# A change to a kernel

A Trainium2 kernel in raw Bass. Each change is traced through the code before it is run; then its result is given, and at the end why.

## The reference

~~~python
import numpy as np
import jax
import jax.numpy as jnp
def _softmax(x, axis=-1):
    return jax.nn.softmax(x, axis=axis)
def _gelu(x):
    return jax.nn.gelu(x, approximate=True)
def _silu(x):
    return jax.nn.silu(x)
def _sigmoid(x):
    return jax.nn.sigmoid(x)
def _layernorm(x, axis=-1, eps=1e-05):
    m = jnp.mean(x, axis=axis, keepdims=True)
    v = jnp.var(x, axis=axis, keepdims=True)
    return (x - m) / jnp.sqrt(v + eps)
def _scatter_add(tgt, idx, src, axis=0):
    return tgt.at[idx].add(src)
def _segment_sum(src, seg, n):
    return jax.ops.segment_sum(src, seg, n)
kernel_name = 'mk_adj_ffn_d1_adj_r2_cdc6bc'
def setup_inputs(seed: int=0):
    np.random.seed(seed)
    _w = jnp.asarray
    def _rec_inputs():
        import jax
        import jax.numpy as jnp
        _gk = jax.random.key(seed)
        x = -0.0005207 + 1.001 * jax.random.normal(jax.random.fold_in(_gk, 1), (8, 1024, 128), jnp.float32)
        _a = jax.random.bernoulli(jax.random.fold_in(_gk, 2), 0.00390625, (1024, 1024))
        _a = jnp.logical_or(_a, jnp.swapaxes(_a, -1, -2))
        _a = jnp.logical_or(_a, jnp.eye(1024, dtype=bool))
        adj = _a.astype(jnp.int32)
        return (x, adj)
    x, adj = _rec_inputs()
    def _L0_gnn_setup():
        import jax, jax.numpy as jnp
        import numpy as np
        import math
        CHUNK = 128
        NUM_HEADS = 4
        EPS = 1e-05
        key = jax.random.key(seed)
        ks = jax.random.split(key, 12)
        B, N, F = (4, 1024, 128)
        x = jax.random.normal(ks[0], (B, N, F), dtype=jnp.float32)
        adj_matrix = jax.random.randint(ks[1], (N, N), 0, 2, dtype=jnp.int32)
        s = 1.0 / math.sqrt(F)
        Wq = jax.random.normal(ks[2], (F, F), dtype=jnp.float32) * s
        bq = jnp.zeros((F,), dtype=jnp.float32)
        Wk = jax.random.normal(ks[3], (F, F), dtype=jnp.float32) * s
        bk = jnp.zeros((F,), dtype=jnp.float32)
        Wv = jax.random.normal(ks[4], (F, F), dtype=jnp.float32) * s
        bv = jnp.zeros((F,), dtype=jnp.float32)
        Wo = jax.random.normal(ks[5], (F, F), dtype=jnp.float32) * s
        bo = jnp.zeros((F,), dtype=jnp.float32)
        gamma = jnp.ones((F,), dtype=jnp.float32)
        beta = jnp.zeros((F,), dtype=jnp.float32)
        return {'x': x, 'adj_matrix': adj_matrix, 'Wq': Wq, 'bq': bq, 'Wk': Wk, 'bk': bk, 'Wv': Wv, 'bv': bv, 'Wo': Wo, 'bo': bo, 'gamma': gamma, 'beta': beta}
    _L0_gnn_all = _L0_gnn_setup()
    _L0_gnn_in = {k: v for k, v in _L0_gnn_all.items() if k in ('Wq', 'bq', 'Wk', 'bk', 'Wv', 'bv', 'Wo', 'bo', 'gamma', 'beta')}
    del _L0_gnn_all
    def _L0_ffn_setup():
        import jax, jax.numpy as jnp
        import numpy as np
        B, T, D, H, E = (16, 2048, 128, 256, 8)
        key = jax.random.key(seed)
        ks = jax.random.split(key, 5)
        x = jax.random.normal(ks[0], (B, T, D), dtype=jnp.float32)
        gate_w = jax.random.normal(ks[1], (D, E), dtype=jnp.float32) * 0.02
        gate_b = jnp.zeros((E,), dtype=jnp.float32)
        W1 = jax.random.normal(ks[2], (E, D, H), dtype=jnp.float32) * 0.02
        b1 = jnp.zeros((E, H), dtype=jnp.float32)
        W2 = jax.random.normal(ks[3], (E, H, D), dtype=jnp.float32) * 0.02
        b2 = jnp.zeros((E, D), dtype=jnp.float32)
        return {'x': x, 'gate_w': gate_w, 'gate_b': gate_b, 'W1': W1, 'b1': b1, 'W2': W2, 'b2': b2}
    _L0_ffn_all = _L0_ffn_setup()
    _L0_ffn_in = {k: v for k, v in _L0_ffn_all.items() if k in ('gate_w', 'gate_b', 'W1', 'b1', 'W2', 'b2')}
    del _L0_ffn_all
    return {'x': x, 'adj': adj, 'L0_gnn_Wq': _L0_gnn_in['Wq'], 'L0_gnn_bq': _L0_gnn_in['bq'], 'L0_gnn_Wk': _L0_gnn_in['Wk'], 'L0_gnn_bk': _L0_gnn_in['bk'], 'L0_gnn_Wv': _L0_gnn_in['Wv'], 'L0_gnn_bv': _L0_gnn_in['bv'], 'L0_gnn_Wo': _L0_gnn_in['Wo'], 'L0_gnn_bo': _L0_gnn_in['bo'], 'L0_gnn_gamma': _L0_gnn_in['gamma'], 'L0_gnn_beta': _L0_gnn_in['beta'], 'L0_ffn_gate_w': _L0_ffn_in['gate_w'], 'L0_ffn_gate_b': _L0_ffn_in['gate_b'], 'L0_ffn_W1': _L0_ffn_in['W1'], 'L0_ffn_b1': _L0_ffn_in['b1'], 'L0_ffn_W2': _L0_ffn_in['W2'], 'L0_ffn_b2': _L0_ffn_in['b2']}
def reference(x, adj, L0_gnn_Wq, L0_gnn_bq, L0_gnn_Wk, L0_gnn_bk, L0_gnn_Wv, L0_gnn_bv, L0_gnn_Wo, L0_gnn_bo, L0_gnn_gamma, L0_gnn_beta, L0_ffn_gate_w, L0_ffn_gate_b, L0_ffn_W1, L0_ffn_b1, L0_ffn_W2, L0_ffn_b2):
    import jax
    import jax.numpy as jnp
    def _L0_gnn_ref(x, adj_matrix, Wq, bq, Wk, bk, Wv, bv, Wo, bo, gamma, beta):
        import jax, jax.numpy as jnp
        import numpy as np
        import math
        CHUNK = 128
        NUM_HEADS = 4
        EPS = 1e-05
        B, N, Fin = x.shape
        H = NUM_HEADS
        Dout = Wq.shape[0]
        Dh = Dout // H
        Nc = N // CHUNK
        q = (x @ Wq.T + bq).reshape(B, N, H, Dh).transpose(0, 2, 1, 3)
        k = (x @ Wk.T + bk).reshape(B, N, H, Dh).transpose(0, 2, 1, 3)
        v = (x @ Wv.T + bv).reshape(B, N, H, Dh).transpose(0, 2, 1, 3)
        kc = k.reshape(B, H, Nc, CHUNK, Dh)
        vc = v.reshape(B, H, Nc, CHUNK, Dh)
        scores = jnp.einsum('bhnd,bhjcd->bhnjc', q, kc) / jnp.sqrt(jnp.asarray(Dh, dtype=q.dtype))
        scores = jnp.clip(scores, -10.0, 10.0)
        mask = adj_matrix.reshape(N, Nc, CHUNK)[None, None]
        scores = jnp.where(mask == 0, jnp.asarray(-10.0, scores.dtype), scores)
        attn = jax.nn.softmax(scores, axis=-1)
        ctx = jnp.einsum('bhnjc,bhjcd->bhnd', attn, vc)
        ctx = ctx.transpose(0, 2, 1, 3).reshape(B, N, Dout)
        out = ctx @ Wo.T + bo
        out = out + x
        mu = jnp.mean(out, axis=-1, keepdims=True)
        var = jnp.mean(jnp.square(out - mu), axis=-1, keepdims=True)
        out = (out - mu) * jax.lax.rsqrt(var + EPS) * gamma + beta
        return out
    def _L0_ffn_ref(x, gate_w, gate_b, W1, b1, W2, b2):
        import jax, jax.numpy as jnp
        import numpy as np
        B, T, D, H, E = (16, 2048, 128, 256, 8)
        Bb, Tt, Dd = x.shape
        Ee = gate_w.shape[1]
        xf = x.reshape(-1, Dd)
        N = xf.shape[0]
        logits = xf @ gate_w + gate_b
        probs = jax.nn.softmax(logits, axis=-1)
        top2_vals, top2_idx = jax.lax.top_k(probs, 2)
        cw = jnp.zeros((N, Ee), dtype=xf.dtype).at[jnp.arange(N)[:, None], top2_idx].add(top2_vals)
        def step(acc, params):
            w1, bb1, w2, bb2, we = params
            h = jax.nn.gelu(xf @ w1 + bb1, approximate=False)
            y = h @ w2 + bb2
            return (acc + we[:, None] * y, None)
        out, _ = jax.lax.scan(step, jnp.zeros_like(xf), (W1, b1, W2, b2, cw.T))
        return out.reshape(Bb, Tt, Dd)
    x = x + _L0_gnn_ref(_layernorm(x, axis=-1), adj, L0_gnn_Wq, L0_gnn_bq, L0_gnn_Wk, L0_gnn_bk, L0_gnn_Wv, L0_gnn_bv, L0_gnn_Wo, L0_gnn_bo, L0_gnn_gamma, L0_gnn_beta)
    x = x + _L0_ffn_ref(_layernorm(x, axis=-1), L0_ffn_gate_w, L0_ffn_gate_b, L0_ffn_W1, L0_ffn_b1, L0_ffn_W2, L0_ffn_b2)
    return x
_drawn_inputs = setup_inputs
def setup_inputs(seed=0):
    import zlib
    import numpy as np
    out = dict(_drawn_inputs(seed))
    spreads = {'L0_gnn_bq': (0.0, 0.573),
     'L0_gnn_bk': (0.0, 0.8),
     'L0_gnn_bv': (0.0, 0.1),
     'L0_gnn_bo': (0.0, 0.332),
     'L0_gnn_gamma': (1.0, 0.2),
     'L0_gnn_beta': (0.0, 0.1),
     'L0_ffn_gate_b': (0.0, 0.798),
     'L0_ffn_b1': (0.0, 0.8),
     'L0_ffn_b2': (0.0, 0.603)}
    factors = {'L0_ffn_gate_w': 4.645, 'L0_ffn_W1': 8.0, 'L0_ffn_W2': 8.0}
    for name, (base, spread) in spreads.items():
        noise = np.random.default_rng([zlib.crc32(name.encode()), seed]).standard_normal(out[name].shape)
        drawn = base * np.exp(spread * noise) if base else spread * noise
        out[name] = jnp.asarray(drawn.astype(out[name].dtype))
    for name, factor in factors.items():
        out[name] = (out[name] * factor).astype(out[name].dtype)
    return out
~~~

## The kernel

This version passes the check below. Parts that the changes do not touch are left out, as marked.

~~~python
from contextlib import ExitStack
import concourse.bass as bass
from concourse import mybir
ALU = mybir.AluOpType
ACT = mybir.ActivationFunctionType
AX = mybir.AxisListType
F32 = mybir.dt.float32
F16 = mybir.dt.float16
BF16 = mybir.dt.bfloat16
I32 = mybir.dt.int32
U32 = mybir.dt.uint32
P = 128
# ... lines 13 to 17 left out
NEWTON = 3
STAT_STEPS = 7 + 3 * NEWTON
def gnn_moe(nc, x, adj, Wq, bq, Wk, bk, Wv, bv, Wo, bo, gamma, beta, gate_w, gate_b, W1, b1, W2, b2, out):
    NB, N, D = x.shape
    T = N // P
    HEADS, DH = 4, 32
    E, _, HID = W1.shape
    KH = HID // P
    HALF = N // 2
# ... lines 27 to 37 stand in the diff
    ROW = D + 5
    RSTD, SHIFT, SHARES, TOKEN = D, D + 1, D + 2, D + 4
    BLOCKS = NB * N // P + PAIRS - 1
    SET = 2 * T
    GATED = (range(0, 1), range(1, 3), range(3, 5), range(5, 7), range(7, 8))
    SETS = len(GATED)
    AHEAD = 8
    assert D == P and HEADS * DH == D and N == 1024 and HALF == 512 and KH == 2 and E == 8
    QSCALE = float(DH) ** -0.5
    SCORE = QKSCALE * QKSCALE
    ctx = ExitStack()
    with ctx:
        def sb(name, shape, dt):
            return ctx.enter_context(nc.sbuf_tensor(name, shape, dt))
        def sem(name):
            return ctx.enter_context(nc.semaphore(name))
        ident = sb("ident", [P, P], F32)
        identb = sb("identb", [P, P], BF16)
# ... lines 56 to 64 left out
        bo_parts = sb("bo_parts", [1, 2, P], F16)
        bo_sum = sb("bo_sum", [1, P], F32)
        ones_row = sb("ones_row", [1, P], F16)
        unscale = sb("unscale", [2, P], F16)
        bv_total = sb("bv_total", [P, 1], F32)
        wqkv_hi = sb("wqkv_hi", [P, 3, P], F16)
        wqkv_lo = sb("wqkv_lo", [P, 3, P], F16)
# ... lines 72 to 77 left out
        ctx_sb = sb("ctx_sb", [P, RING, HALF], F32)
        adj_raw = [x1[:, NB - 4 + t, 0:N].bitcast(I32) for t in range(4)] + \
            [ctx_sb[:, 2 * t:2 * t + 2, :].rearrange("p r n -> p (r n)").bitcast(I32) for t in range(T - 4)]
        xn = sb("xn", [P, 3, T, P], F32)
        xT_hi = sb("xT_hi", [P, 2, HALF], F16)
        xT_lo = sb("xT_lo", [P, 2, HALF], F16)
        qk_hi = sb("qk_hi", [P, 4, HALF], F16)
        qk_lo = sb("qk_lo", [P, 4, HALF], F16)
        stack_mem = sb("stack_mem", [P, 2 * HEADS * N + 2 * T * P], F32)
# ... lines 87 to 93 stand in the diff
        def prob_at(s, u):
            r = s % 4
            part = w_mem[2 * r + u][:, :] if r < 2 else prob_ring[:, (2 * (r - 2) + u) * 2 * HALF:(2 * (r - 2) + u + 1) * 2 * HALF]
            return part.rearrange("p (h n) -> p h n", h=2)
# ... lines 98 to 105 stand in the diff
        vec_raw = ctxT[0:E * KH + 3, 0, 0:P]
        res = sb("res", [P, 2, TH, P], F32)
        wqkvo_raw = res[:, 0, :, :]
        stats = sb("stats", [P, 4 * T, 6], F32)
        mean, shift, msq, var_e, rstd = [
            sb(name, [P, NB * T], F32) for name in ("mean", "shift", "msq", "var_e", "rstd")]
        shift2 = sb("shift2", [P, 2, TH], F32)
        stats2 = sb("stats2", [P, TH, 6], F32)
        moments2 = sb("moments2", [P, 2, TH, 2], F32)
# ... lines 115 to 118 left out
        def take(*dims):
# ... lines 120 to 122 left out
            first = sum(taken)
# ... lines 124 to 140 left out
        region, before, amount, offset, start, column, steps = [take(1) for _ in range(7)]
# ... lines 142 to 147 left out
        valid_rows = take(P)[0:1, :].bitcast(F16).rearrange("p (c n) -> p c n", c=2)
# ... lines 149 to 153 left out
        b2_split = xn[0:E, 0, 1, :].bitcast(F16).rearrange("p (i d) -> p i d", i=2)
        b2_ring = ctxT[0:2, :, :].rearrange("p a n -> p (a n)").bitcast(F16).rearrange("p (r n) -> p r n", r=AHEAD)
        blk = ctx_sb[:, :, :].rearrange("p r n -> p (r n)")[:, 0:AHEAD * ROW].rearrange("p (r c) -> p r c", c=ROW)
        blk_x2 = ctx_sb[:, :, :].rearrange("p r n -> p (r n)")[:, AHEAD * ROW:AHEAD * (ROW + P)].rearrange("p (r d) -> p r d", r=AHEAD)
# ... lines 158 to 163 left out
        score_ps = ctx.enter_context(nc.psum_tensor("score_ps", [P, 4, HALF], F32))
        sum_ps = ctx.enter_context(nc.psum_tensor("sum_ps", [P, 2, HALF], F32))
        side_ps = ctx.enter_context(nc.psum_tensor("side_ps", [P, 2, HALF], F32))
        den_ps = side_ps[:, 1, 0:HALF // 2]
        qk_dram = nc.dram_tensor("qk_dram", (4, P, N), F16, kind="Internal").ap()
        b2_dram = nc.dram_tensor("b2_dram", (2, E * E, 2 * P), F16, kind="Internal").ap()
# ... lines 170 to 174 left out
        consts_ready = sem("consts_ready")
# ... lines 176 to 206 left out
        den_added = sem("den_added")
        ctx_copied = sem("ctx_copied")
        rinv_ready = sem("rinv_ready")
        rspread_ready = sem("rspread_ready")
        scaled_ready = sem("scaled_ready")
        chunk_added = sem("chunk_added")
        tail_step = sem("tail_step")
# ... lines 214 to 252 left out
        rows_begun = sem("rows_begun")
        blk_turned = sem("blk_turned")
        blk_hi_ready = sem("blk_hi_ready")
        blk_lo_ready = sem("blk_lo_ready")
        z_done = sem("z_done")
        gelu_done = sem("gelu_done")
        y_done = sem("y_done")
        half_done = sem("half_done")
        target_ready = sem("target_ready")
# ... lines 262 to 268 stand in the diff
        BATCHES = (range(0, 1), range(1, NB - 4), range(NB - 4, NB))
        def wait(eng, s, value):
            if not isinstance(value, int) or value > 0:
                eng.wait_ge(s, value)
        def batches(body):
            for b in range(NB):
                body(b)
        out_rows = out.rearrange("b n d -> (b n) d")
        def from_all(v, b, t):
# ... lines 278 to 280 left out
        def x1_rows(first, end=None):
# ... lines 282 to 285 left out
        def _(sp):
# ... lines 287 to 295 left out
                sp.dma_start(vec_raw[E * KH + i:E * KH + i + 1, :], v.rearrange("(o d) -> o d", o=1)).then_inc(w_loaded, 16)
            load_x(1)
            adj_v = adj.rearrange("(t p) k -> p t k", t=T)
            for t in range(T):
                sp.dma_start(adj_raw[t], adj_v[:, t, :]).then_inc(adj_loaded[t], 16)
            for i, v in enumerate((bo, gamma, beta)):
                sp.dma_start(rows_bc[:, i, :], v.partition_broadcast(P)).then_inc(rows_loaded, 16)
            sp.dma_start(gate_b_bc[:], gate_b.partition_broadcast(P)).then_inc(rows_loaded, 16)
            sp.dma_start(gate_raw[:], gate_w).then_inc(rows_loaded, 16)
# ... lines 305 to 311 stand in the diff
            sp.wait_ge(den_added, STEPS * NB)
            for k in range(KH):
                sp.dma_start(w1_raw[k][:, :].rearrange("p (e n) -> p e n", e=E),
                             W1.rearrange("e d (k n) -> k d e n", k=KH)[k]).then_inc(ffn_w_loaded, 16)
                sp.dma_start(w2_k[k][:, :].rearrange("p (e d) -> p e d", e=E),
                             W2.rearrange("e (k p) d -> k p e d", p=P)[k]).then_inc(ffn_w_loaded, 16)
            sp.wait_ge(res_ready, 2 * LAST)
            sp.dma_start(b2_raw, b2).then_inc(ffn_w_loaded, 16)
            sp.wait_ge(b2_ready, 1)
# ... lines 321 to 328 left out
            sp.wait_ge(chunk_added, STEPS * NB)
# ... lines 330 to 335 left out
                    sp.wait_ge(target_ready, i - AHEAD + 1)
                    sp.wait_ge(rows_ready, i - AHEAD + 1)
                sp.dma_start(blk[:, i % AHEAD, :], rows_dram[bass.ds(first, P), :]).then_inc(blk_loaded[i % AHEAD], 16)
                sp.dma_start(b2_ring[:, i % AHEAD, :],
                             b2_dram[:, bass.ds(pair_at, 1), :].rearrange("i o d -> i (o d)")).then_inc(b2_loaded[i % AHEAD], 16)
            for i in range(AHEAD):
                sp.wait_ge(stored[i], 16 * len(range(i, BLOCKS, AHEAD)))
        @block.gpsimd
        def _(pool):
# ... lines 345 to 361 stand in the diff
                for i in range(E - 2):
                    pool.memset(row_ends[:, i:i + 1], float((i + 1) * (i + 2) // 2)).then_inc(consts_made, 1)
                pool.memset(onesb[:], 1.0).then_inc(consts_made, 1)
                pool.memset(earlier[:], 0.0).then_inc(consts_made, 1)
                pool.iota(xn[:, 2, 0, 0:TILES].bitcast(I32), [[P, TILES]], channel_multiplier=1).then_inc(consts_made, 1)
                pool.iota(xn[:, 2, 1, 0:PAIRS].bitcast(I32), [[1, PAIRS]], channel_multiplier=0).then_inc(consts_made, 1)
                pool.iota(xn[:, 2, 2, 0:1].bitcast(I32), [[1, 1]], channel_multiplier=1).then_inc(consts_made, 1)
                pool.wait_ge(consts_made, E + (E - 2) + 5)
                pool.affine_select(out=earlier[:], in_=earlier[:], compare_op=ALU.is_ge, fill=1.0, base=0,
                                   pattern=[[-1, P]], channel_multiplier=1).then_inc(consts_made, 1)
            def add_beta(bb):
                pool.wait_ge(xn_ready, 2 * bb + 2)
                pool.tensor_tensor(x1_tiles(bb), x1_tiles(bb), rows_bc[:, 2:3, :].to_broadcast([P, T, P]),
                                   ALU.add).then_inc(x_beta_ready, 1)
            def normalise(b, s):
                g, k, half = STEPS * b + s, s % T, s // T
# ... lines 378 to 384 stand in the diff
                else:
                    pool.wait_ge(chunk_added, g)
                    pool.tensor_tensor(fresh, fresh, by, ALU.mult).then_inc(scaled_ready, 1)
                    pool.wait_ge(scaled_ready, (T - 1) * n + k)
                    if k == T - 1:
                        wait(pool, wo_done, n - 1)
                    pool.tensor_tensor(ctxT[:, half, :] if k == T - 1 else ctx_acc[:], ctx_acc[:], fresh,
                                       ALU.add).then_inc(chunk_added, 1)
            def post_root(n):
                pool.wait_ge(moments2_ready, n + 1)
                wait(pool, y_ready, n - 1)
# ... lines 396 to 439 left out
                pool.indirect_dma_start(out_rows, bass.IndirectOffsetOnAxis(target[:, i % AHEAD:i % AHEAD + 1], 0),
                                        stage[:, i % AHEAD, :], None, bounds_check=NB * N - 1,
                                        oob_is_err=False).then_inc(stored[i % AHEAD], 16)
            def body(b, par=None):
                par = b % 2 if par is None else par
                first, last = isinstance(b, int) and b == 0, isinstance(b, int) and b == LAST
                second = isinstance(b, int) and b == 1
                for s in range(STEPS):
                    if s == 0 and not first and not second:
# ... lines 449 to 458 stand in the diff
                        post_final(b - 1, 0)
                    if s == 9 and not last:
                        add_beta(b + 1)
            batches(body)
            post_root(2 * LAST - 1)
            normalise(LAST, STEPS - 8)
            normalise(LAST, STEPS - 7)
            root3(0)
            normalise(LAST, STEPS - 6)
            normalise(LAST, STEPS - 5)
            root3(1)
            post_final(LAST - 1, 1)
            post_root(2 * LAST)
            root3(2)
            post_final(LAST, 0)
            root3(3)
            scatter(range(0, T))
            post_root(2 * LAST + 1)
            post_final(LAST, 1)
# ... lines 478 to 487 left out
        def _(act):
# ... lines 489 to 498 left out
            def prep_xn(bb, tiles):
                if tiles[0] == 0:
                    act.wait_ge(shift_ready, min(bb, 2) + 1)
                    wait(act, res_ready, 2 * (bb - 2))
# ... lines 503 to 518 left out
            def qk_high(bb, i, bank=0):
                act.wait_ge(qk_proj_done, 4 * bb + i + 1)
                wait(act, parts_stored, 64 * (bb - 1) + 32 * (i // 2 + 1))
# ... lines 522 to 528 left out
            def stack_parts(bb, par, i):
# ... lines 530 to 532 left out
                for r, part in enumerate(order):
                    if r == 0:
                        wait(act, qk_done, 2 * STEPS * (bb - 1))
                    act.dma_start(dst[DH * r:DH * r + DH, par, :, :],
# ... lines 537 to 541 left out
            def ctx_copy(b, s):
                g = STEPS * b + s
                act.wait_ge(ctx_done, g + 1)
                wait(act, chunk_added, g - RING + 1)
                act.activation(ctx_sb[:, g % RING, :], sum_ps[:, s % 2, :], ACT.Copy).then_inc(ctx_copied, 1)
# ... lines 547 to 567 left out
            def body(b, par=None):
                par = b % 2 if par is None else par
                first, last = isinstance(b, int) and b == 0, isinstance(b, int) and b == LAST
                second = isinstance(b, int) and b == 1
                for s in range(STEPS):
                    exp(b, s, 0)
                    if s > DEPTH:
                        ctx_copy(b, s - DEPTH - 1)
                    elif not first:
                        ctx_copy(b - 1, s - DEPTH - 1 + STEPS)
                    if not last:
# ... lines 579 to 585 left out
                    if not last:
# ... lines 587 to 597 left out
            for s in range(STEPS - DEPTH - 1, STEPS):
                ctx_copy(LAST, s)
            post_y(2 * LAST - 1, range(TH))
# ... lines 601 to 610 left out
            def x2T_copy(c):
# ... lines 612 to 614 left out
                wait(act, gate_done, c - 1)
# ... lines 616 to 620 left out
            def w1_high(k):
                if k == 0:
                    act.wait_ge(ffn_w_loaded, 16 * (2 * KH + 1))
                    act.wait_ge(chunk_added, STEPS * NB)
# ... lines 625 to 634 left out
            post_y(2 * LAST, range(TH))
# ... lines 636 to 640 left out
            post_y(2 * LAST + 1, range(TH))
# ... lines 642 to 654 left out
            def blk_high(i):
                act.wait_ge(blk_turned, i + 1)
                wait(act, z_done, 2 * (i - AHEAD) + 2)
                act.activation(blk_hi[:, i % AHEAD, :], side(i % 2)[:, 0:P], ACT.Copy).then_inc(blk_hi_ready, 1)
            experts = [[act.alloc_register(f"expert_{j}_{n}") for n in range(8)] for j in range(2)]
            def load_experts(c):
                last = min(4 * c + 4, BLOCKS)
                act.load(experts[c % 2][0:2 * (last - 4 * c)], act_table[0:1, 8 * c:2 * last])
            def gelu(i, e):
# ... lines 664 to 666 left out
                wait(act, y_done, 2 * (i - 4) + e + 1)
# ... lines 668 to 683 left out
        def _(dve):
# ... lines 685 to 744 left out
                dve.tensor_copy(pair_no[:], xn[:, 2, 1, 0:PAIRS].bitcast(I32)).then_inc(zeros_made, 1)
                dve.tensor_copy(lane[:], xn[:, 2, 2, 0:1].bitcast(I32)).then_inc(zeros_made, 1)
            def clip(b, s, u):
                dve.wait_ge(qk_done, 2 * STEPS * b + 2 * s + u + 1)
                if u == 0:
                    wait(dve, ctx_done, STEPS * b + s - 3)
                    wait(dve, den_added, STEPS * b + s - 3)
                k, half = s % T, s // T
                dve.scalar_tensor_tensor(
# ... lines 754 to 771 stand in the diff
                n = 2 * b + half
                dve.wait_ge(wo_done, n + 1)
                wait(dve, x1_ready, n)
                dve.tensor_tensor(res[:, half, :, :], side_tiles(0), xn[:, b % 3, half * TH:half * TH + TH, :],
                                  ALU.add).then_inc(res_ready, 1)
            def post_stats(n):
                dve.wait_ge(res_ready, n + 1)
                wait(dve, moments2_ready, n)
                for t in range(TH):
                    ins = dve.bn_stats(stats2[:, t, :], res[:, n % 2, t, :])
                ins.then_inc(stats2_done, 1)
            def post_moments(n):
                dve.wait_ge(stats2_done, n + 1)
                wait(dve, shift2_ready, n - 1)
# ... lines 786 to 799 left out
            for t in range(T):
                dve.wait_ge(adj_loaded[t], 16)
                dve.tensor_scalar(mask_at(t), adj_raw[t].rearrange("p (k q) -> p k q", k=T), 0.0, 2 * LIMIT * SCORE,
                                  ALU.not_equal, ALU.mult).then_inc(mask_made, 1)
# ... lines 804 to 813 left out
            def body(b, par=None):
                par = b % 2 if par is None else par
                first, last = isinstance(b, int) and b == 0, isinstance(b, int) and b == LAST
                second = isinstance(b, int) and b == 1
                for s in range(STEPS):
                    if first and s < T:
                        dve.wait_ge(limit_ready, s + 1)
                    if first and s == 0:
                        dve.wait_ge(mask_turned, T)
                    clip(b, s, 0)
                    if not last:
                        if s in (3, 4):
                            xT_low(b + 1, s - 3)
# ... lines 827 to 848 stand in the diff
                    if first and s == 14:
                        prep_rsqrt(2)
            batches(body)
            def stats_of(b):
                dve.wait_ge(x1_ready, 2 * b + 3)
                wait(dve, moments3_ready, b - 1)
                for t in range(T):
                    ins = dve.bn_stats(stats3[:, b % 2 * T + t, :], x1_tiles(b)[:, t, :])
                ins.then_inc(stats3_done, 1)
# ... lines 858 to 885 left out
            def gate_choice(g):
# ... lines 887 to 911 left out
                wait(dve, slot_ready, g)
# ... lines 913 to 917 left out
                wait(dve, prefix_done, g)
# ... lines 919 to 1040 left out
            def blk_norm(i):
                row = blk[:, i % AHEAD, :]
                dve.wait_ge(blk_loaded[i % AHEAD], 16 * (i // AHEAD + 1))
                wait(dve, blk_turned, i - AHEAD + 1)
                dve.tensor_scalar(blk_x2[:, i % AHEAD, :], row[:, 0:D], row[:, RSTD:RSTD + 1], row[:, SHIFT:SHIFT + 1], ALU.mult,
                                  ALU.add).then_inc(blk_normed, 1)
            def blk_low(i):
                dve.wait_ge(blk_hi_ready, i + 1)
                wait(dve, z_done, 2 * (i - AHEAD) + 2)
# ... lines 1050 to 1052 left out
            def load_experts(c):
                last = min(4 * c + 4, BLOCKS)
                dve.load(experts[c % 2][0:2 * (last - 4 * c)], pe_table[0:1, 8 * c:2 * last])
            def w1_copy(i, e):
                u = 2 * i + e
                at = dve.snap(experts[i // 4 % 2][2 * (i % 4) + e], min_val=0, max_val=(E - 1) * P)
                wait(dve, z_done, u - 3)
                dve.tensor_copy(w1_ring[:, u % 4, :], w1_parts[:, bass.ds(4 * at, 4 * P)]).then_inc(w1_copied, 1)
            def combine(i):
                row = blk[:, i % AHEAD, :]
                dve.wait_ge(blk_loaded[i % AHEAD], 16 * (i // AHEAD + 1))
                wait(dve, stored[i % AHEAD], 16 * (i // AHEAD))
                dve.scalar_tensor_tensor(out=target[:, i % AHEAD:i % AHEAD + 1], in0=row[:, TOKEN:TOKEN + 1],
                                         scalar=float(CAP - 1), in1=barred[:, i:i + 1], op0=ALU.min,
                                         op1=ALU.max).then_inc(target_ready, 1)
                dve.wait_ge(y_done, 2 * i + 2)
                dve.scalar_tensor_tensor(out=stage[:, i % AHEAD, :], in0=sum_ps[:, i % 2, 0:P], scalar=row[:, SHARES:SHARES + 1],
                                         in1=row[:, 0:D], op0=ALU.mult, op1=ALU.add).then_inc(half_done, 1)
                dve.wait_ge(half_done, i + 1)
                dve.scalar_tensor_tensor(out=stage[:, i % AHEAD, :], in0=sum_ps[:, i % 2, P:2 * P],
# ... lines 1073 to 1093 stand in the diff
            dve.memset(count, 0.0).then_inc(zeros_made, 1)
            for v in (needs, ends_a, ends_b):
# ... lines 1096 to 1104 stand in the diff
            post_stats(2 * LAST)
            post_moments(2 * LAST)
            gate_logits(0)
            stats_of(2)
            gate_choice(0)
            stats_of(3)
            gate_slots(0)
            gate_logits(1)
            post_res(LAST, 1)
            post_stats(2 * LAST + 1)
            post_moments(2 * LAST + 1)
# ... lines 1116 to 1123 left out
            dve.wait_ge(chunk_added, STEPS * NB)
# ... lines 1125 to 1154 left out
                    blk_low(i + 3)
                    w1_copy(i + 3, 0)
                    w1_copy(i + 3, 1)
                combine(i)
        @block.tensor
        def _(pe):
            def turn(dst, src, idn):
                return pe.transpose(dst, src, idn)
            def three(dst, a_hi, a_lo, b_hi, b_lo):
# ... lines 1164 to 1170 stand in the diff
            ins.then_inc(w_turned, 1)
            pe.matmul(side(1)[:, 0:E * KH + 3], vec_raw, ident[0:E * KH + 3, 0:E * KH + 3],
                      start=True, stop=True).then_inc(w_turned, 1)
            def xT(bb, c, bank=0):
                pe.wait_ge(xn_ready, 2 * bb + c + 1)
                for t in range(TH):
                    ins = turn(side_tiles(bank)[:, t, :], xn[:, bb % 3, c * TH + t, :], ident[:])
                ins.then_inc(xT_done, 1)
            def qk_proj(bb, i, bank=0):
# ... lines 1180 to 1188 left out
            def scores(b, par, s, u):
# ... lines 1190 to 1192 left out
                wait(pe, clip_done, 2 * STEPS * b + 2 * s + u - 1)
                for h in (2 * u, 2 * u + 1):
                    ins = pe.matmul(score_ps[:, h, :], kstack[:, par, h, k * P:k * P + P],
                                    qstack[:, par, h, half * HALF:half * HALF + HALF], start=True, stop=True)
                ins.then_inc(qk_done, 1)
            def contexts(b, par, s):
                k, g = s % T, STEPS * b + s
                if s == 0:
                    pe.wait_ge(v_ready, 2 * b + 2)
                pe.wait_ge(exp_done, 2 * g + 2)
                wait(pe, ctx_copied, g - 1)
                for h in range(HEADS):
                    head = slice(DH * h, DH * h + DH)
                    ins = pe.matmul(sum_ps[head, s % 2, :], v_sb[:, par, k, head], prob_at(s, h // 2)[:, h % 2, :],
# ... lines 1207 to 1221 stand in the diff
                for i in range(2):
                    pe.matmul(side_tiles(0), ones_row[0:1, :], bo_parts[:, i:i + 1, :].to_broadcast([1, TH, P]),
                              start=(i == 0), stop=False)
                pe.wait_ge(chunk_added, T * (n + 1))
                for t in range(TH):
                    ins = pe.matmul(side_tiles(0)[:, t, :], ctxT[:, n % 2, t * P:t * P + P], woT[:], start=False,
                                    stop=(t == TH - 1))
                ins.then_inc(wo_done, 1)
            pe.wait_ge(w_split, 5)
# ... lines 1231 to 1242 left out
            for k in range(T):
# ... lines 1244 to 1247 left out
                for t in range(T):
                    ins = turn(side(k % 2).bitcast(BF16)[:, t * P:t * P + P], mask_at(t)[:, k, :], identb[:])
# ... lines 1250 to 1252 left out
            def body(b, par=None):
                par = b % 2 if par is None else par
                first, last = isinstance(b, int) and b == 0, isinstance(b, int) and b == LAST
                m, n, bb = 2 * b - 1, 2 * b, b + 1
                def next_scores(s, u):
                    if s + 1 < STEPS:
                        scores(b, par, s + 1, u)
                    elif not last:
                        scores(b + 1, 1 - par, 0, u)
                def old_contexts(s):
                    if s >= DEPTH:
                        contexts(b, par, s - DEPTH)
                    elif not first:
                        contexts(b - 1, 1 - par, s - DEPTH + STEPS)
                def old_denominators(s):
                    if s >= DEPTH:
                        denominators(b, s - DEPTH)
                    elif not first:
                        denominators(b - 1, s - DEPTH + STEPS)
                for s in range(STEPS):
# ... lines 1273 to 1275 left out
                    if not last:
                        if s == 2:
                            wait(pe, res_ready, m - 1)
# ... lines 1279 to 1288 left out
                    if s == 8 and not first:
                        if not last:
                            pe.wait_ge(qk_lo_ready, 4 * bb + 4)
                        else:
                            pe.wait_ge(res_ready, m - 1)
                        wo(n - 2)
                    if s == 10 and not last:
                        if first:
                            pe.wait_ge(qk_lo_ready, 4 * bb + 4)
                        else:
                            pe.wait_ge(res_ready, m)
                        v_proj(bb, 0)
# ... lines 1301 to 1313 stand in the diff
                    else:
                        old_contexts(s)
                        next_scores(s, 1)
                        old_denominators(s)
            batches(body)
            for s in range(STEPS - DEPTH, STEPS):
                contexts(LAST, LAST % 2, s)
                denominators(LAST, s)
            pe.wait_ge(res_ready, 2 * LAST)
            wo(2 * LAST)
            def turn_x2(c):
                pe.wait_ge(x2_ready, c + 1)
                wait(pe, x2T_ready, c - 1)
                b, half = c // 2, c % 2
                for t in range(TH):
                    ins = turn(score_ps[:, c % 2, t * P:t * P + P], x2_mem[:, T * b + half * TH + t, :], ident[:])
                ins.then_inc(x2T_done, 1)
            def gate(c):
                pe.wait_ge(x2T_ready, c + 1)
                g = [c // 2 in of for of in GATED].index(True)
                if c == 2 * GATED[g].start:
                    wait(pe, gate_dve, GATE_OPS * (g - 2) + 1)
# ... lines 1336 to 1353 left out
            def turn_table():
                pe.wait_ge(table_step, 23)
                pe.wait_ge(res_ready, 2 * NB)
                for c in range(5):
                    ins = pe.matmul(side(c // 4)[0:1, c % 4 * P:c % 4 * P + P], block_cols[:, c:c + 1], ident[:], start=True, stop=True)
# ... lines 1359 to 1363 left out
            def turn_blk(i):
                pe.wait_ge(blk_normed, i + 1)
                wait(pe, blk_lo_ready, i - 1)
                turn(side(i % 2)[:, 0:P], blk_x2[:, i % AHEAD, :], ident[:]).then_inc(blk_turned, 1)
            experts = [[pe.alloc_register(f"expert_{j}_{n}") for n in range(8)] for j in range(2)]
            def load_experts(c):
                last = min(4 * c + 4, BLOCKS)
                pe.load(experts[c % 2][0:2 * (last - 4 * c)], pe_table[0:1, 8 * c:2 * last])
            def hidden(i, e):
# ... lines 1373 to 1376 left out
                wait(pe, gelu_done, u - 3)
# ... lines 1378 to 1383 left out
            def second(i, at, next_at):
# ... lines 1385 to 1388 left out
                wait(pe, rows_ready, i - 1)
# ... lines 1390 to 1408 left out
            pe.wait_ge(res_ready, 2 * LAST + 1)
            wo(2 * LAST + 1)
# ... lines 1411 to 1463 left out
~~~

## The check

Each version is built for the chip and then run in the instruction-level simulator with its race detector on. The run must end, and the outputs must be finite and agree with the reference within bounds. A version can fail by a data race, a semaphore race, a deadlock, NaN or inf, wrong values, a read of memory that it has not written, or a refusal by the build. The simulator fills memory that was never written with NaN and refuses most reads of bytes that still belong to an earlier tile. The race detector takes semaphore waits and drains, with what follows from them, as order. Queue order serves between TensorE's matmuls and transposes, except in the row-tile case below; on another engine it does not order a compute instruction's write after an earlier compute instruction's read, whatever the distance. It also counts as data races, when nothing orders them, two engines on one PSUM bank and 32-partition quadrant, reads included; two matmuls from different row tiles of one tiling mode into one bank and quadrant; and two Pool instructions in which different Q7 cores both read or both write the same 16 partitions, the cores being counted from each operand's start partition. A wait on an engine's compute instruction covers its earlier compute instructions. Most reads of SBUF or PSUM bytes last written under another tensor's name are refused, padding included.

## Change 1, to the kernel above

~~~diff
--- before.py
+++ after.py
@@ -27,11 +27,12 @@
     TH = T // 2
     STEPS = 2 * T
     STACKS = 8
-    GROUP = 4
-    GROUPS = STEPS // GROUP
-    RING = 3 * GROUP
+    GROUP = 8
+    TAIL = 4
+    RING = 12
+    SPREADS = 8
     DEPTH = 2
-    LAG = GROUP + 4
+    LAG = 12
     PAIRS = E * (E - 1) // 2
     CAP = NB * N
     DUMMY = PAIRS * CAP
@@ -87,7 +88,8 @@
         qstack, kstack = [stack_mem[:, HEADS * N * i:HEADS * N * (i + 1)].bitcast(F16)
                           .rearrange("p (a h n) -> p a h n", a=2, h=HEADS) for i in range(2)]
         v_sb = stack_mem[:, 2 * HEADS * N:].rearrange("p (a t d) -> p a t d", a=2, t=T)
-        gather = sb("gather", [P, 2, GROUP, DH], F32)
+        gather = sb("gather", [P, GROUP, DH + 1], F32)
+        gather_last = sb("gather_last", [P, TAIL, DH + 1], F32)
         w_mem = [sb(f"w{1 + i // KH}_{i % KH}", [P, E * P], F32) for i in range(2 * KH)]
         prob_ring = sb("prob_ring", [P, 2 * HEADS * HALF + HALF // 2], F32)
         w1_raw, w2_k = w_mem[0:KH], w_mem[KH:2 * KH]
@@ -98,8 +100,8 @@
         def mask_at(t):
             return w_mem[t // 2][:, t % 2 * HALF:(t % 2 + 1) * HALF].bitcast(BF16).rearrange("p (k q) -> p k q", k=T)
         rinv = prob_ring[:, 2 * HEADS * HALF:]
-        rspread = sb("rspread", [P, 2 * GROUP, HALF], F32)
-        w1_parts = rspread[:, GROUP:2 * GROUP, :].rearrange("p r n -> p (r n)").bitcast(F16)
+        rspread = sb("rspread", [P, SPREADS, HALF], F32)
+        w1_parts = rspread[:, SPREADS // 2:SPREADS, :].rearrange("p r n -> p (r n)").bitcast(F16)
         w1_split = w1_parts.rearrange("p (e i k n) -> p e i k n", e=E, i=2, k=KH)
         ctx_acc = sb("ctx_acc", [P, HALF], F32)
         ctxT = sb("ctxT", [P, 2, HALF], F32)
@@ -262,7 +264,19 @@
         rows_ready = sem("rows_ready")
         stored = [sem(f"stored{i}") for i in range(AHEAD)]
         LAST = NB - 1
-        CONSTS = 4 + 2 * GROUP + 2
+        SIZES = [GROUP] * (LAST * STEPS // GROUP) + [TAIL] * (STEPS // TAIL)
+        STARTS = [sum(SIZES[:G]) for G in range(len(SIZES) + 1)]
+        def group_of(g):
+            G = [STARTS[G] <= g < STARTS[G + 1] for G in range(len(SIZES))].index(True)
+            return G, g - STARTS[G]
+        SPREAD_BY = (7, 8, 9, 11, 13, 15, 17, 18, 19, 20, 21, 22, 23, 24, 25, 26)
+        CHUNK_BY = (5, 6, 7, 8, 10, 11, 13, 14, 16, 18, 19, 20, 21, 22, 23, 24)
+        def due(g, late, by):
+            if g < STEPS * LAST:
+                return range(max(g - late, 0), g - late + 1)
+            s, first = g - STEPS * LAST, STEPS * (LAST - 1)
+            return range(first + (by[s - 1] if s else STEPS - late), first + by[s])
+        CONSTS = 5 + 2 + GROUP + TAIL
         MORE_CONSTS = E + (E - 2) + 6
         GATE_OPS = 27
         TABLE_OPS = 29
@@ -305,7 +319,7 @@
             sp.wait_ge(mask_made, T)
             load_x(2)
             sp.wait_ge(consts_ready, CONSTS)
-            zeros_and_ones = gather[:, :, :, :].rearrange("p c j d -> p (c j d)")
+            zeros_and_ones = gather[:, :, :].rearrange("p j d -> p (j d)")
             for r in range(PAIRS + 1):
                 sp.dma_start(rows_dram[CAP * r:CAP * r + P, :], zeros_and_ones[:, 0:ROW]).then_inc(rows_begun, 16)
             sp.wait_ge(ctx_done, STEPS * NB)
@@ -345,17 +359,18 @@
             pool.memset(ident[:], 0.0).then_inc(consts_ready, 1)
             pool.memset(identb[:], 0.0).then_inc(consts_ready, 1)
             pool.memset(gather[:], 0.0).then_inc(consts_ready, 1)
+            pool.memset(gather_last[:], 0.0).then_inc(consts_ready, 1)
             pool.memset(shift2[:], 0.0).then_inc(x1_ready, 1)
             pool.memset(neg_half[:], -0.5).then_inc(rstd2_ready, 1)
             pool.memset(ones_row[:], 1.0).then_inc(bo_step, 1)
             pool.memset(unscale[:], 1.0 / WSCALE).then_inc(consts_ready, 1)
-            pool.wait_ge(consts_ready, 4)
-            for c in range(2):
-                for j in range(GROUP):
-                    pool.memset(gather[:, c, j, 2 * j + c:DH:2 * GROUP], 1.0).then_inc(consts_ready, 1)
+            pool.wait_ge(consts_ready, 5)
             for m in (ident, identb):
                 pool.affine_select(out=m[:], in_=m[:], compare_op=ALU.not_equal, fill=1.0, base=0,
                                    pattern=[[-1, P]], channel_multiplier=1).then_inc(consts_ready, 1)
+            for columns, n in ((gather, GROUP), (gather_last, TAIL)):
+                for j in range(n):
+                    pool.memset(columns[:, j, 2 * j + 1:DH + 1:2 * n], 1.0).then_inc(consts_ready, 1)
             def more_consts():
                 for e in range(E):
                     pool.memset(rank[:, e:e + 1], float(E - e)).then_inc(consts_made, 1)
@@ -378,7 +393,7 @@
                 n = 2 * b + half
                 pool.wait_ge(ctx_copied, g + 1)
                 pool.wait_ge(rspread_ready, g + 1)
-                fresh, by = ctx_sb[:, g % RING, :], rspread[:, s % (2 * GROUP), :]
+                fresh, by = ctx_sb[:, g % RING, :], rspread[:, s % SPREADS, :]
                 if k == 0:
                     wait(pool, chunk_added, g)
                     pool.tensor_tensor(ctx_acc[:], fresh, by, ALU.mult).then_inc(chunk_added, 1)
@@ -449,10 +464,8 @@
                         post_root(2 * b - 3)
                     if s == 12 and not first:
                         post_root(2 * b - 2)
-                    if s >= LAG:
-                        normalise(b, s - LAG)
-                    elif not first:
-                        normalise(b - 1, s - LAG + STEPS)
+                    for n in due(STEPS * b + s, LAG, CHUNK_BY):
+                        normalise(n // STEPS, n % STEPS)
                     if s == 5 and not first and not second:
                         post_final(b - 2, 1)
                     if s == 14 and not first:
@@ -754,18 +767,18 @@
                     out=prob_at(s, u), in0=score_ps[:, 2 * u:2 * u + 2, :], scalar=-LIMIT * SCORE,
                     in1=limit[:, k:k + 1, half * HALF:half * HALF + HALF].to_broadcast([P, 2, HALF]),
                     op0=ALU.max, op1=ALU.min).then_inc(clip_done, 1)
-            def invert(b, i):
-                G = GROUPS * b + i
-                dve.wait_ge(den_added, GROUP * (G + 1))
-                wait(dve, rspread_ready, GROUP * G)
+            def invert(G):
+                dve.wait_ge(den_added, STARTS[G + 1])
+                wait(dve, rspread_ready, STARTS[G])
                 dve.reciprocal(rinv[:], den_ps).then_inc(rinv_ready, 1)
             def spread(b, s):
-                g, j = STEPS * b + s, s % GROUP
+                g = STEPS * b + s
+                G, j = group_of(g)
                 if j == 0:
-                    dve.wait_ge(rinv_ready, g // GROUP + 1)
-                wait(dve, chunk_added, g - 2 * GROUP + 1)
+                    dve.wait_ge(rinv_ready, G + 1)
+                wait(dve, chunk_added, g - SPREADS + 1)
                 for c in range(2):
-                    ins = dve.stream_shuffle(rspread[:, s % (2 * GROUP), c * (HALF // 2):(c + 1) * (HALF // 2)], rinv[:],
+                    ins = dve.stream_shuffle(rspread[:, s % SPREADS, c * (HALF // 2):(c + 1) * (HALF // 2)], rinv[:],
                                              [2 * j + c] * DH)
                 ins.then_inc(rspread_ready, 1)
             def post_res(b, half):
@@ -827,22 +840,20 @@
                         if s in (5, 6, 7, 8):
                             qk_low(b + 1, s - 5)
                     if not first:
-                        if s in (9, 13):
-                            post_res(b - 1, s // 13)
-                        if s in (9, 13):
-                            post_stats(2 * b - 2 + s // 13)
+                        if s in (9, 14):
+                            post_res(b - 1, s // 14)
+                        if s in (9, 14):
+                            post_stats(2 * b - 2 + s // 14)
                         if s in (11, 15):
                             post_moments(2 * b - 2 + s // 15)
-                    if s % GROUP == 2:
-                        if s > GROUP:
-                            invert(b, s // GROUP - 1)
-                        elif not first:
-                            invert(b - 1, GROUPS - 1)
+                    g = STEPS * b + s
+                    if g - 2 in STARTS[1:] and (not last or s == 2):
+                        invert(STARTS.index(g - 2) - 1)
                     clip(b, s, 1)
-                    if s >= GROUP + 2:
-                        spread(b, s - GROUP - 2)
-                    elif not first:
-                        spread(b - 1, s - GROUP - 2 + STEPS)
+                    for n in due(g, GROUP + 2, SPREAD_BY):
+                        if last and n in STARTS[:-1] and n >= STEPS * LAST:
+                            invert(STARTS.index(n))
+                        spread(n // STEPS, n % STEPS)
                     if first and s in (9, 10, 11, 13):
                         i = (9, 10, 11, 13).index(s)
                         prep_stats(2, BATCHES[2][i:i + 1])
@@ -1073,21 +1084,21 @@
                                          scalar=row[:, SHARES + 1:SHARES + 2], in1=stage[:, i % AHEAD, :], op0=ALU.mult,
                                          op1=ALU.add).then_inc(rows_ready, 1)
             def last_contexts():
-                g, first = STEPS * LAST, STEPS - GROUP
+                g, first = STEPS * LAST, STEPS - TAIL
                 slots = [ctx_sb[:, (g + s) % RING, :] for s in range(first, STEPS)]
                 dve.wait_ge(ctx_copied, STEPS * NB)
                 for s in range(first, STEPS):
                     dve.wait_ge(rspread_ready, g + s + 1)
-                    dve.tensor_tensor(slots[s - first], slots[s - first], rspread[:, s % (2 * GROUP), :], ALU.mult).then_inc(tail_step, 1)
-                for j in range(1, GROUP):
-                    dve.wait_ge(tail_step, GROUP + j - 1)
+                    dve.tensor_tensor(slots[s - first], slots[s - first], rspread[:, s % SPREADS, :], ALU.mult).then_inc(tail_step, 1)
+                for j in range(1, TAIL):
+                    dve.wait_ge(tail_step, TAIL + j - 1)
                     dve.tensor_tensor(slots[0], slots[0], slots[j], ALU.add).then_inc(tail_step, 1)
-                dve.wait_ge(tail_step, 2 * GROUP - 1)
+                dve.wait_ge(tail_step, 2 * TAIL - 1)
                 dve.wait_ge(chunk_added, g + first)
                 dve.wait_ge(wo_done, 2 * LAST)
-                dve.tensor_tensor(ctxT[:, 1, :], ctx_acc[:], slots[0], ALU.add).then_inc(chunk_added, GROUP)
-            spread(LAST, STEPS - GROUP - 2)
-            spread(LAST, STEPS - GROUP - 1)
+                dve.tensor_tensor(ctxT[:, 1, :], ctx_acc[:], slots[0], ALU.add).then_inc(chunk_added, TAIL)
+            spread(LAST, STEPS - TAIL - 2)
+            spread(LAST, STEPS - TAIL - 1)
             dve.wait_ge(exp_done, 2 * STEPS * NB)
             dve.wait_ge(rows_begun, 16 * (PAIRS + 1))
             dve.memset(chosen[:, SET, :], 0.0).then_inc(zeros_made, 1)
@@ -1096,9 +1107,9 @@
                 dve.memset(v[:, 0:16], 0.0)
             dve.tensor_copy(x1_rows(0, NB)[:, :, TOKEN], token_no[:])
             stats_of(0)
-            invert(LAST, GROUPS - 1)
-            for j in range(GROUP):
-                spread(LAST, STEPS - GROUP + j)
+            invert(len(SIZES) - 1)
+            for j in range(TAIL):
+                spread(LAST, STEPS - TAIL + j)
             stats_of(1)
             last_contexts()
             post_res(LAST, 0)
@@ -1164,7 +1175,7 @@
                 pe.matmul(dst, a_hi, b_hi, start=True, stop=False)
                 pe.matmul(dst, a_hi, b_lo, start=False, stop=False)
                 return pe.matmul(dst, a_lo, b_hi, start=False, stop=True)
-            pe.wait_ge(consts_ready, CONSTS)
+            pe.wait_ge(consts_ready, 5 + 2)
             pe.wait_ge(w_loaded, 16 * 8)
             for i in range(4):
                 ins = turn(side_tiles(0)[:, i, :], wqkvo_raw[:, i, :], ident[:])
@@ -1207,15 +1218,18 @@
                                     start=True, stop=True, tile_position=(0, DH * h))
                 ins.then_inc(ctx_done, 1)
             def denominators(b, s):
-                j = s % GROUP
+                G, j = group_of(STEPS * b + s)
+                columns = gather if SIZES[G] == GROUP else gather_last
+                if b == 0 and s == 0:
+                    pe.wait_ge(consts_ready, CONSTS)
                 if j == 0:
-                    wait(pe, rinv_ready, GROUPS * b + s // GROUP)
+                    wait(pe, rinv_ready, G)
                 pe.wait_ge(exp_done, 2 * (STEPS * b + s) + 2)
                 for c in range(2):
                     for h in range(HEADS):
-                        ins = pe.matmul(den_ps[DH * h:DH * h + DH, :], gather[:, c, j, :],
+                        ins = pe.matmul(den_ps[DH * h:DH * h + DH, :], columns[:, j, 1 - c:DH + 1 - c],
                                         prob_at(s, h // 2)[:, h % 2, c * (HALF // 2):(c + 1) * (HALF // 2)],
-                                        start=(j == 0 and c == 0), stop=(j == GROUP - 1 and c == 1),
+                                        start=(j == 0 and c == 0), stop=(j == SIZES[G] - 1 and c == 1),
                                         tile_position=(0, DH * h))
                 ins.then_inc(den_added, 1)
             def wo(n):
@@ -1301,13 +1315,13 @@
                     if s == 11 and not last:
                         pe.wait_ge(v_ready, 2 * bb + 1)
                         v_proj(bb, 1)
-                    if s == 12 and not first:
+                    if s == 13 and not first:
                         if last:
                             pe.wait_ge(res_ready, m)
                         else:
                             pe.wait_ge(v_ready, 2 * bb + 2)
                         wo(m)
-                    if s % GROUP == (DEPTH - 1) % GROUP:
+                    if STEPS * b + s - DEPTH + 1 in STARTS:
                         old_denominators(s)
                         next_scores(s, 1)
                         old_contexts(s)
~~~

### Trace

1. Hunks in order.
   - Constants: `GROUP` 4→8, `TAIL=4`, `RING` stays 12, `SPREADS=8`, `LAG` 8→12, `GROUPS` gone.
   - `gather` becomes `[P, 8, 33]`; `gather_last` `[P, 4, 33]` is new.
   - `rspread` is renamed in size only; `w1_parts` is its slots 4..7.
   - `SIZES`, `STARTS`, `group_of`, `due`, two schedules, `CONSTS`.
   - SP view of `gather`; Pool constants; Pool `normalise` slot and schedule.
   - DVE `invert`, `spread`, `post_res`/`post_stats` at 9 and 14, tail.
   - PE: first wait of 7, `denominators`, `wo(m)` at step 13, order test on `STARTS`.

2. Numbers. `LAST*STEPS` = 112, so `SIZES` is 14 eights and 4 fours, sum 128. `STARTS` = 0, 8, ..., 112, 116, 120, 124, 128. `group_of(127)` gives G=17, j=3, in range.

3. SBUF growth: `gather` 1024→1056 bytes, `gather_last` 528 bytes, so +560 bytes per partition. The other tensors keep their size. The total cannot be formed from the printed lines.

4. Does `CONSTS` match? Pool increments: ident, identb, gather, gather_last, unscale = 5; two `affine_select` = 7; 8+4 column memsets = 19. `CONSTS` = 5+2+8+4 = 19. The wait for 5 orders the selects and column memsets after the clears. PE's wait for 7 covers ident and identb but not the columns; the first reader, `denominators(0, 0)`, has `pe.wait_ge(consts_ready, CONSTS)`. The printed increments all come from Pool, so no different set meets a wait.

5. Do the selector columns point at the right rows? For GROUP, ones are at 2j+1 and 2j+17. With c=0 the slice is 1:33, giving rows 2j and 2j+16. With c=1 the slice 0:32 gives 2j+1 and 2j+17. The shuffle reads `2 * j + c`, at most 15. For TAIL the ones are at 2j+1+8i, at most 31. Every one of the 32 rows receives a positive sum, so `reciprocal` meets no zero. The 33rd column (32) is zeroed and in bounds.

6. Does SP's fill row change meaning? `ROW` = 133 of 264 columns. Index 128 is j=3 col 29, 129 col 30, 130 col 31, 131 col 32, 132 is j=4 col 0. Ones for j=3 are at 7 and 23, and for j=4 at 9 and 25, so RSTD, SHIFT, both shares and TOKEN are all 0. Before, SHIFT was 1 (c=1, j=0, col 1), and the shares and token were 0. A filler row with zero shares stays finite, and `barred` still sets its target. The wait for `CONSTS` precedes the DMA.

7. PSUM group of 8. `start=(j == 0 and c == 0)` is per quadrant h, once per group; the Trainium skill (PSUM) says this clears the bank × quadrant, and the rest accumulate. Four heads have four quadrants. The longer group is broken only if another matmul opens in side bank 1 during the body. The printed `xT` and `qk_proj` default to bank 0, and `wo` uses `side_tiles(0)`; the call arguments are left out.

8. Group hand-off, block 0. PE step 9: 9-1=8 is in `STARTS`, so `denominators(0,7)` runs first, making `den_added` 8. DVE g=10: g-2=8, `invert(0)` after `clip(10,0)`, wait 8 met. PE step 10 runs `contexts(8)`, `scores(11,1)` (needs `clip(10,1)`, just after the invert), then `denominators(8)` waiting `rinv_ready` 1. No cycle. This wait also keeps PE off bank 1 while DVE reads it. Step 1 satisfies the test through STARTS[0], but in block 0 only the order of calls that do nothing changes.

9. `rinv` reuse: `invert(1)` at g=18 waits `rspread_ready` 8; `due(17,10)` is spread 7, so it is met and both shuffles of each earlier spread are covered. `spread(8)` then waits `rinv_ready` 2 and `chunk_added` 1; chunk 0 is Pool's at g=12. Before g=10 `range(0, negative)` is empty.

10. Ring of 12: ACT copies chunk n at step n+3 and waits `chunk_added` n-11; Pool takes chunk n-12 at step n, needing spread n-12 at DVE step n-2. Three steps of slack remain.

11. Last block, spreads: s=0 gives 102 (`STEPS - late` = 6, by 7), s=1 103, s=2 104, s=3 105-106, s=4 107-108, s=5 109-110, s=6 111-112, s=7..15 give 113..121. Then 122 and 123, `invert(17)`, 124..127. Nothing is missed or repeated.
    Inverts: 13 at s=2 (112), 14 before 112 at s=6, 15 before 116 at s=10, 16 before 120 at s=14. `invert(14)` needs `den_added` 116: PE step 5. It needs `rspread_ready` 112: spread 111 in the same step. PE `denominators(116)` at the end of step 6 waits `rinv_ready` 15, after `scores(7,1)`, which needs only `clip(6,1)`, already issued.

12. Last block, chunks: 100, 101, 102, 103, 104-105, 106, 107-108, 109, 110-111, 112-113, 114, ..., 119 at s=15; then steps 8..11 of LAST are 120..123, and DVE adds 124..127 with +4, total 128. Tightest slot waits: spread 112 at s=6 needs `chunk_added` 105, chunk 104, Pool s=4, whose spread was DVE s=2. Spread 120 at s=14 needs chunk 112, Pool s=9. Spread 127 needs chunk 119, in Pool's s=15. All close backwards in time.

13. Is `wo` fed in time? `wo(2b-1)` waits `chunk_added` 16b: chunk 16b-1 is now at Pool step 11 of block b (step 8 in the last block), before PE step 13. `post_res(b-1,1)` at DVE 14 follows, `14 // 14` = 1, `9 // 14` = 0; `post_moments` at 15 still follows its stats. `wo(2b-2)` at step 8 needs chunk 16b-9, Pool step 3. Side bank 0 is next used at s=2 of the next block (s=8 if that is the last block), behind a wait for `res_ready` `m - 1` = 2b there, which includes the moved `post_res`.

14. `ctxT` overwrite: chunk 16b+15 comes at block b+1 step 11 (step 8 if that is the last block) and waits `wo_done` 2b, from `wo(2b-1)` at block b step 13. Pool step 12's `post_root(2b-2)` waits for DVE step 11, which does not wait on a later Pool step.

15. Where ACT calls `prep_xn`, which waits `res_ready`, is left out; `res_ready` comes one DVE step later, and the printed lines show no loop.

16. Tail: slots (112+12..15)%12 = 4..7 hold copies 124..127. `tail_step` goes 4, then 3 adds, wait 7 = `2 * TAIL - 1`. `wo_done` 14 covers `wo(13)`, the last reader of `ctxT[:, 1]`. `w1_parts` stays behind the printed waits for `chunk_added` 128.

17. Weighing: no printed line gives a fault. The riskiest access is `reciprocal` on `den_ps` and `rinv` with mixed group sizes; it is closed by `dve.wait_ge(den_added, STARTS[G + 1])`, the `rspread_ready` wait and PE's `wait(pe, rinv_ready, G)`. Remaining risk lies in the left-out calls. A pass is forecast.

Verdict before the run: it passes the check (chance of passing: 85 in 100).

### Result

The version passed the check. It also gave the right result on a Trainium2 chip.

## Why change 1 passed

A near version produced NaN or inf:

~~~text
NonfiniteError: prob_ring has 16384 nonfinite elements, 50%
~~~

From that version to this one (the hunks that bear on the fault; 3 others are left out):

~~~diff
--- before.py
+++ after.py
@@ -89,5 +89,6 @@
                           .rearrange("p (a h n) -> p a h n", a=2, h=HEADS) for i in range(2)]
         v_sb = stack_mem[:, 2 * HEADS * N:].rearrange("p (a t d) -> p a t d", a=2, t=T)
-        gather = sb("gather", [P, 2, GROUP, DH], F32)
+        gather = sb("gather", [P, GROUP, DH + 1], F32)
+        gather_last = sb("gather_last", [P, TAIL, DH + 1], F32)
         w_mem = [sb(f"w{1 + i // KH}_{i % KH}", [P, E * P], F32) for i in range(2 * KH)]
         prob_ring = sb("prob_ring", [P, 2 * HEADS * HALF + HALF // 2], F32)
@@ -359,15 +360,16 @@
             pool.memset(identb[:], 0.0).then_inc(consts_ready, 1)
             pool.memset(gather[:], 0.0).then_inc(consts_ready, 1)
+            pool.memset(gather_last[:], 0.0).then_inc(consts_ready, 1)
             pool.memset(shift2[:], 0.0).then_inc(x1_ready, 1)
             pool.memset(neg_half[:], -0.5).then_inc(rstd2_ready, 1)
             pool.memset(ones_row[:], 1.0).then_inc(bo_step, 1)
             pool.memset(unscale[:], 1.0 / WSCALE).then_inc(consts_ready, 1)
-            pool.wait_ge(consts_ready, 4)
+            pool.wait_ge(consts_ready, 5)
             for m in (ident, identb):
                 pool.affine_select(out=m[:], in_=m[:], compare_op=ALU.not_equal, fill=1.0, base=0,
                                    pattern=[[-1, P]], channel_multiplier=1).then_inc(consts_ready, 1)
-            for c in range(2):
-                for j in range(GROUP):
-                    pool.memset(gather[:, c, j, 2 * j + c:DH:2 * GROUP], 1.0).then_inc(consts_ready, 1)
+            for columns, n in ((gather, GROUP), (gather_last, TAIL)):
+                for j in range(n):
+                    pool.memset(columns[:, j, 2 * j + 1:DH + 1:2 * n], 1.0).then_inc(consts_ready, 1)
             def more_consts():
                 for e in range(E):
@@ -1218,4 +1220,5 @@
             def denominators(b, s):
                 G, j = group_of(STEPS * b + s)
+                columns = gather if SIZES[G] == GROUP else gather_last
                 if b == 0 and s == 0:
                     pe.wait_ge(consts_ready, CONSTS)
@@ -1225,5 +1228,5 @@
                 for c in range(2):
                     for h in range(HEADS):
-                        ins = pe.matmul(den_ps[DH * h:DH * h + DH, :], gather[:, c, j, :],
+                        ins = pe.matmul(den_ps[DH * h:DH * h + DH, :], columns[:, j, 1 - c:DH + 1 - c],
                                         prob_at(s, h // 2)[:, h % 2, c * (HALF // 2):(c + 1) * (HALF // 2)],
                                         start=(j == 0 and c == 0), stop=(j == SIZES[G] - 1 and c == 1),
~~~

The fragile place is `dve.reciprocal(rinv[:], den_ps)`, which inverts all 32 rows of each quadrant, while a tail group fills them from only 4 steps. The code decides it: the ones written over a whole group must reach every row. With `GROUP` 8 they sit at 2j+1 and 2j+17; with `TAIL` 4, `columns[:, j, 2 * j + 1:DH + 1:2 * n]` has a period of 8, so 4 steps times 2 halves times 4 copies cover 32 rows. `columns = gather if SIZES[G] == GROUP else gather_last` picks the right set.

The near version used the period-16 `gather` for the tail groups too. With j from 0 to 3 that fills rows 0 to 7 and 16 to 23, leaving 16 of 32 rows at zero, whose reciprocals are infinite. `rinv` is the last 256 columns of `prob_ring`: 128 × 256 = 32768 elements, half of them 16384, the message's count and its 50%. The shuffle selects only rows `2 * j + c`, at most 7 in a tail group, but its operand is the whole `rinv[:]`, so it reads the rows with the infinities too; whether outputs would be right without the check was not run.

The extra column and the slice `1 - c:DH + 1 - c` serve both halves from one tensor, shifting the ones by one row.

The trace in hindsight. The forecast was right. Step 5 decided it: "Every one of the 32 rows receives a positive sum, so `reciprocal` meets no zero", worked out for both group sizes, is what the near version lacked. Step 15 rested on left-out calls to `prep_xn`, step 7 on left-out call arguments, and step 3 had no printed total; the pass settles these for the build and the simulator, and the chip run gave the right result. The closing step named the right instruction, `reciprocal` on `den_ps`, though it cited waits for it and not the coverage of rows from step 5.

To carry over. When a change makes the size of an accumulation group vary, check for each size that the selector columns fill every row that a whole-tile `reciprocal` reads and a later operand covers, including rows that no later instruction selects.
